# A change to a kernel

A Trainium2 kernel in raw Bass. Each change is traced through the code before it is run; then its result is given, and at the end why.

## The inputs

From the reference program:

~~~python
kernel_name = 'mk_sandwich_d4_jaxref_r8_8b810b'
~~~

The reference program's inputs, by name, type and shape:

~~~text
L0_attn_x: float32 [8, 256, 128]
L0_attn_W_in: float32 [128, 416]
L0_attn_conv_k: float32 [4, 1, 160]
L0_attn_theta: float32 [1, 1, 32, 4, 8]
L0_attn_decay_slopes: float32 [28]
L0_attn_anchor_slopes: float32 [4]
L0_attn_score_scale: float32 [32]
L0_attn_W_re: float32 [4, 4]
L0_attn_W_im: float32 [4, 4]
L0_attn_norm_scale: float32 [8]
L0_attn_W_out: float32 [128, 128]
L0_ffn_w1: float32 [8, 512, 128]
L0_ffn_w2: float32 [8, 128, 256]
L0_ffn_router_w: float32 [8, 128]
L1_attn_Wqkv: float32 [384, 128]
L1_attn_bqkv: float32 [384]
L1_attn_Wout: float32 [128, 128]
L1_attn_bout: float32 [128]
L1_ffn_Wr: float32 [8, 128]
L1_ffn_W1: float32 [8, 128, 512]
L1_ffn_b1: float32 [8, 512]
L1_ffn_W2: float32 [8, 512, 128]
L1_ffn_b2: float32 [8, 128]
L2_attn_W_attn: float32 [128, 384]
L2_attn_W_proj: float32 [128, 128]
L2_ffn_ln1_weight: float32 [128]
L2_ffn_ln1_bias: float32 [128]
L2_ffn_ln2_weight: float32 [128]
L2_ffn_ln2_bias: float32 [128]
L2_ffn_qkv_weight: float32 [192, 128]
L2_ffn_proj_weight: float32 [128, 128]
L2_ffn_router_weight: float32 [128, 8]
L2_ffn_moe_w1: float32 [8, 128, 256]
L2_ffn_moe_w2: float32 [8, 256, 128]
L3_attn_Wc_down: float32 [128, 64]
L3_attn_Wq_up: float32 [64, 128]
L3_attn_Wkv_up: float32 [64, 16]
L3_attn_Wc_proj: float32 [128, 128]
L3_ffn_w_gate: float32 [16, 128]
L3_ffn_w1_e: float32 [16, 64, 128]
L3_ffn_w3_e: float32 [16, 64, 128]
L3_ffn_w2_e: float32 [16, 128, 64]
L3_ffn_w1_s: float32 [128, 128]
L3_ffn_w3_s: float32 [128, 128]
L3_ffn_w2_s: float32 [128, 128]
~~~

## The kernel

This version passes the check below. Parts that the changes do not touch are left out, as marked.

~~~python
from contextlib import ExitStack
import numpy as np
import concourse.bass as bass
from concourse import mybir
ALU = mybir.AluOpType
ACT = mybir.ActivationFunctionType
AX = mybir.AxisListType
F32 = mybir.dt.float32
BF16 = mybir.dt.bfloat16
POOL_GROUPS = 3
P = 128
NB, L = 8, 256
T = L // P
D = 128
# ... lines 15 to 28 left out
SLOT = 64
# ... lines 30 to 46 left out
PACKS = {
    "const": Pack([("ident", P), ("rank8", 64), ("rank16", 256), ("rank4", 16), ("decay_pos", L)]),
# ... lines 49 to 61 left out
PACKS_BF = {"cbf": Pack([("ident", P), ("mask_q", 384), ("mask_k", 384), ("before", P), ("ones", P)])}
def block_program(nc, x, packs, packs_bf, out):
    ctx = ExitStack()
    with ctx:
# ... lines 66 to 74 left out
        X = sb("X", [P, NB * T, D])
        H1 = sb("H1", [P, NB * T, D])
        h = sb("h", [P, T, D])
        hT = sb("hT", [P, L])
# ... lines 79 to 102 left out
        QS, KS = sb("QS", [P, T * NH, SLOT], BF16), sb("KS", [P, T * NH, SLOT], BF16)
        QT, KT = sb("QT", [P, NH // 2, L], BF16), sb("KT", [P, NH // 2, L], BF16)
# ... lines 105 to 110 left out
        turned = lambda b: b[:].rearrange("p m d -> p (m d)").bitcast(BF16).rearrange("p (b q) -> p b q", q=L)
        QTs, KTs = (QT[:], turned(wA)), (KT[:], turned(wB))
        QSs = (QS[:], flat2[:, 0:T * NH * SLOT // 2].bitcast(BF16).rearrange("p (n s) -> p n s", s=SLOT))
# ... lines 114 to 143 left out
        sc2 = sb("sc2", [P, T * NH, NB])
        ex2 = sb("ex2", [P, T * NH, NB])
        mx2, sm2 = sb("mx2", [P, T * NH]), sb("sm2", [P, T * NH])
        ao, aoT = sb("ao", [P, T * NH, HD]), sb("aoT", [P, L])
        PS = ctx.enter_context(nc.psum_tensor("PS", [P, 8, 512], F32))
# ... lines 149 to 154 stand in the diff
        ROUTE_AT = {L0_FFN: 3, L1_FFN: 2, L3_FFN: 1}
        EXP_AT = {L0_FFN: 4, L1_FFN: 1, L3_FFN: 1}
        x_rest = sem("x_rest")
        x_in, w_in, wb_in, st_out = sem("x_in"), {n: sem("in_" + n) for n in PACKS}, sem("in_cbf"), sem("st_out")
        consts, cbf_ready, second_sets = sem("consts"), sem("cbf_ready"), sem("second_sets")
        pool_turn, dve_turn = sem("pool_turn"), sem("dve_turn")
        hd_stat, hd_rstd, hd_h, hd_tr, hd_hT = (sem("hd_" + n) for n in ("stat", "rstd", "h", "tr", "hT"))
        tl_stat, tl_rstd = sem("tl_stat"), sem("tl_rstd")
        y_ready, x_done = sem("y_ready"), sem("x_done")
        a_w, a_soft, a_z, a_lg, a_p, a_u, a_red, a_trig, a_pp, a_ab, a_pr, a_sum, a_arg, a_yT = (
            sem("a_" + n) for n in "w soft z lg p u red trig pp ab pr sum arg yT".split())
        AT = {l: {n: sem(f"t{l}_{n}") for n in (own + " qkv tr m st pt pv ot otr o oT oTs").split()}
              for l, own in ((L1_ATTN, "ld ks qs kq va s mx mtr mev"), (L2_ATTN, "ld ks qs kq va pn"),
                             (L3_ATTN, "ld ks qs kq va s mx mtr mev lat lats"))}
# ... lines 169 to 175 left out
        head0, k = {}, 0
# ... lines 177 to 190 left out
        LOADS = {L1_ATTN: 2, L2_ATTN: 2, L3_ATTN: 1}
# ... lines 192 to 203 left out
        def within(i, u_off):
            return not isinstance(i, int) or 0 <= i + u_off < NB
        def split_keys(engine, l):
            nk = KEY_HEADS[l]
            kn = slice(0, T * NH, NH) if nk == 1 else slice(0, T * NH)
            cur, dst = kf[:, 0:T * nk], KS[:].rearrange("p n (s d) -> p n s d", d=HD)[:, kn]
# ... lines 210 to 218 left out
            if nk == 1:
                engine.tensor_copy(KS[:, 1:T * NH:NH, 0:PARTS], KS[:, 0:T * NH:NH, 0:PARTS])
                engine.drain()
            engine.sem_inc(AT[l]["ks"], 1)
        def split_queries(engine, l, par):
# ... lines 224 to 233 left out
            engine.sem_inc(AT[l]["qs"], 1)
# ... lines 235 to 251 left out
        def _(sp):
            xt = x.rearrange("b (t p) d -> p (b t) d", p=P)
            first = 2 * T
            sp.dma_start(X[:, 0:first, :], xt[:, 0:first, :]).then_inc(x_in, 16)
            for n in PACKS:
                sp.dma_start(W[n][:], packs[n]).then_inc(w_in[n], 16)
                if n == "l0a":
                    sp.dma_start(X[:, first:, :], xt[:, first:, :]).then_inc(x_rest, 16)
# ... lines 260 to 263 left out
            sp.dma_start(yt[:, 0:early_tiles, :], X[:, 0:early_tiles, :]).then_inc(st_out, 16)
            sp.wait_ge(x_done, 1 + tails)
            sp.dma_start(yt[:, early_tiles:, :], X[:, early_tiles:, :]).then_inc(st_out, 16)
            sp.wait_ge(st_out, 32)
        @block.gpsimd
        def _(pool):
            def rstd(stat, ready, count, mv, ve, rs):
                pool.wait_ge(stat, count)
# ... lines 272 to 274 left out
            def head_rstd(count):
                rstd(hd_stat, hd_rstd, count, hmv, hve, hrs)
            def tail_rstd(count):
                rstd(tl_stat, tl_rstd, count, tmv, tve, trs)
# ... lines 279 to 284 left out
            pool.memset(QS[:], 0.0)
            pool.memset(KS[:], 0.0)
# ... lines 287 to 292 left out
            pool.memset(KS[:, :, PARTS:PARTS + AUG], -1.0)
            pool.memset(VA[:, :, :, HD:HD + 1], 1.0)
            pool.drain().then_inc(consts, 1)
            for l in run:
                if own_head(l):
                    head_rstd(head0[l] + 1)
                if l in (L1_ATTN, L3_ATTN):
                    a, nk = AT[l], KEY_HEADS[l]
                    def values_for(u, par):
                        pool.wait_ge(a["ld"], (u + 1) * LOADS[l])
# ... lines 303 to 307 left out
                    def one(i, par):
                        if within(i, 1):
                            values_for(i + 1, 1 - par)
                        if within(i, 2):
                            head_rstd(i + (head0[l] + 4))
                            pool.wait_ge(a["ld"], (i + 3) * LOADS[l])
# ... lines 314 to 320 left out
                        if within(i, -1):
                            tail_rstd(i + tail0[l])
                    head_rstd(head0[l] + 2)
                    iterations(pool, l, one)
                    continue
                if l == L2_ATTN:
                    a = AT[l]
                    def values_for(u, par):
                        pool.wait_ge(a["ld"], (u + 1) * LOADS[l])
# ... lines 330 to 332 left out
                        pool.tensor_copy(VA[:, :, :, 0:HD],
                                         vfs[par].rearrange("p (t a) d -> p t a d", t=T)).then_inc(a["va"], 1)
                    def one(i, par):
                        if within(i, 1):
                            pool.wait_ge(a["ld"], (i + 2) * LOADS[l])
# ... lines 338 to 349 stand in the diff
                    iterations(pool, l, one)
                    continue
                if l == L2_FFN:
                    def inner_rstd(u):
                        rstd(m_st, m_rs, u + 1, nmv, nve, nrs)
                    def products(u):
                        mine = range(T * NG - POOL_GROUPS, T * NG)
                        pool.wait_ge(m_ld, u + 1)
# ... lines 358 to 368 left out
                    head_rstd(head0[l] + 2)
                    for i in range(NB - 1):
# ... lines 371 to 373 left out
                        head_rstd(i + (head0[l] + 3))
# ... lines 375 to 377 left out
                if l in FF:
                    head_rstd(head0[l] + 2)
# ... lines 380 to 386 left out
                    with pool.Fori(0, NB - 1) as i:
                        tail_rstd(i + (tail0[l] + 1))
                        head_rstd(i + (head0[l] + 3))
                    tail_rstd(NB + tail0[l])
                    continue
                with pool.Fori(0, NB) as i:
                    if l == L0_ATTN:
                        for c in range(CHUNKS):
# ... lines 395 to 401 left out
                            if c == 1:
                                head_rstd(i + (head0[l] + 2))
                    tail_rstd(i + (tail0[l] + 1))
        @block.scalar
        def _(act):
# ... lines 407 to 419 stand in the diff
                    head_copy(l, head0[l] + 1, plain=True)
                if l == L0_ATTN:
                    act.wait_ge(w_in["l0a"], 16)
                    act.activation(slope[:, 0:1], w("l0a", "slope"), ACT.Abs)
                    act.drain()
# ... lines 425 to 451 left out
                    def unit(i, more):
# ... lines 453 to 458 left out
                        head_copy(l, i + (head0[l] + 2))
# ... lines 460 to 473 left out
                elif l in (L1_ATTN, L3_ATTN):
                    a = AT[l]
                    width, ntr, half = (2 * L if l == L1_ATTN else 384), COPIES[l], NH // 4
                    def latent(u):
                        act.wait_ge(a["lat"], u + 1)
                        act.activation(latT[:], PS[0:64, 7, 0:L], ACT.Copy).then_inc(a["lats"], 1)
                    def parts_copy(u, n, dst, bank=7):
                        act.wait_ge(a["tr"], u * ntr + (n + 1))
                        act.activation(dst, PSB[:, bank, 0:dst.shape[1] * L].rearrange("p (a b) -> p a b", b=L),
                                       ACT.Copy).then_inc(a["kq"], 1)
                    def maxima_copy(u, k, par):
                        act.wait_ge(a["mtr"], u * 2 + (k + 1))
                        act.activation(QTs[par][:, k * half:(k + 1) * half, :],
                                       PSB[:, 7, :].rearrange("p (a b) -> p a b", b=L), ACT.Copy).then_inc(a["mev"], 1)
                    def outputs(u):
                        act.wait_ge(a["pv"], u * QUADS + QUADS)
                        act.activation(OT, PS[:, 4:6, :].rearrange("p a b -> p (a b)"), ACT.Copy).then_inc(a["ot"], 1)
                    def outputs_copy(u):
                        act.wait_ge(a["oT"], u + 1)
                        act.activation(oT[:], PS[:, 6, L:2 * L], ACT.Copy).then_inc(a["oTs"], 1)
# ... lines 494 to 499 left out
                    def one(i, par):
                        A, M, B, D = within(i, 0), within(i, 1), within(i, 2), within(i, -1)
                        lo, hi = slice(0, half), slice(half, 2 * half)
                        for k in range(NH):
                            if k == 0 and B and l == L3_ATTN:
                                latent(i + 2)
                            if k < NH - AHEAD and A:
# ... lines 507 to 509 left out
                            if k == 2 and A:
# ... lines 511 to 513 left out
                            if k == 6 and B and l == L1_ATTN:
                                parts_copy(i + 2, 0, KTs[par][:, lo])
                            if k == 8 and B:
                                parts_copy(i + 2, ntr - 3, QTs[par][:, lo])
                            if k == 9 and B:
                                head_copy(l, i + (head0[l] + 4))
                            if k == 11 and M:
                                maxima_copy(i + 1, 0, 1 - par)
                            if k == 13 and B:
                                parts_copy(i + 2, ntr - 2, KTs[par][:, 0:1] if l == L3_ATTN else KTs[par][:, hi])
                            if k == 15 and A:
                                outputs(i)
                            if k == 15 and B:
                                parts_copy(i + 2, ntr - 1, QTs[par][:, hi])
# ... lines 528 to 530 left out
                    head_copy(l, head0[l] + 2)
                    if l == L1_ATTN:
                        parts_copy(0, 0, KT[:, 0:half], 2)
                    parts_copy(0, ntr - 3, QT[:, 0:half], 0)
                    iterations(act, l, one)
                elif l == L2_ATTN:
                    a, half = AT[l], NH // 4
                    lo, hi = slice(0, half), slice(half, 2 * half)
                    def parts_copy(u, n, dst, bank=7):
                        act.wait_ge(a["tr"], u * 4 + (n + 1))
                        act.activation(dst, PSB[:, bank, :].rearrange("p (a b) -> p a b", b=L),
                                       ACT.Copy).then_inc(a["kq"], 1)
                    def outputs(u):
                        act.wait_ge(a["pv"], u * QUADS + QUADS)
                        act.activation(OT, PS[:, 4:6, :].rearrange("p a b -> p (a b)"), ACT.Copy).then_inc(a["ot"], 1)
                    def outputs_copy(u):
                        act.wait_ge(a["oT"], u + 1)
                        act.activation(oT[:], PS[:, 6, L:2 * L], ACT.Copy).then_inc(a["oTs"], 1)
# ... lines 549 to 556 left out
                        act.activation(pair(PG[p]), PS[:, b:b + 2, 0:384], ACT.Relu, scale=SM_SCALE)\
                           .then_inc(a["pt"], 1)
                    def one(i, par):
                        A, B, D = within(i, 0), within(i, 1), within(i, -1)
                        for p in range(NH // 2):
                            if A:
# ... lines 563 to 581 stand in the diff
                elif l == L2_FFN:
                    f = FF[l]
                    act.wait_ge(w_in["l2f"], 16)
                    def inner_copy(u):
                        act.wait_ge(m_tr, u + 1)
                        act.activation(n1T[:], PS[:, 1, 0:L], ACT.Identity, scale=w("l2f", "ln1w"),
# ... lines 588 to 591 left out
                    def short_copy(u):
                        act.wait_ge(m_aT, u + 1)
                        act.activation(aoT[:], PS[:, 1, 0:L], ACT.Copy).then_inc(m_aTs, 1)
# ... lines 595 to 604 left out
                    head_copy(l, head0[l] + 2)
# ... lines 606 to 608 left out
                    for i in range(NB - 1):
# ... lines 610 to 615 left out
                        head_copy(l, i + (head0[l] + 3))
# ... lines 617 to 620 left out
                else:
# ... lines 622 to 633 left out
                    with act.Fori(0, NB) as i:
                        for c in range(n_chunks):
# ... lines 636 to 648 left out
                            if l == L3_FFN and c == 0:
                                act.wait_ge(f["cn"], i + 1)
                                for t in range(T):
                                    ins = act.activation(cwx[:, t, :, :],
                                                         cwn[:, t].unsqueeze(2).to_broadcast([P, E16, F16]), ACT.Copy)
                                ins.then_inc(f["c"], 1)
                            if c == HEAD_AT[l]:
                                act.wait_ge(hd_tr, i + (head0[l] + 2))
                                act.activation(hN[:], TR, ACT.Copy).then_inc(f["hn"], 1)
                                if l == L1_FFN:
                                    act.drain()
                                    act.activation(hT[:], hN[:], ACT.Copy).then_inc(hd_hT, 1)
                            if c == EXP_AT[l]:
                                gate_exp(i + 1)
                        if l != L1_FFN:
                            act.activation(hT[:], hN[:], ACT.Copy).then_inc(hd_hT, 1)
        @block.tensor
# ... lines 666 to 675 stand in the diff
            for l in run:
                if own_head(l):
                    pe.wait_ge(hd_h, head0[l] + 1)
                    if head0[l]:
                        pe.wait_ge(hd_hT, head0[l])
                    for t in range(T):
                        ins = pe.transpose(TR[:, t * P:(t + 1) * P], h[:, t, :], ident)
# ... lines 683 to 687 left out
                def unit_ready(i):
                    pe.wait_ge(hd_hT, i + (head0[l] + 1))
                def y_free(i):
                    pe.wait_ge(x_done, i + (tail0[l] + 1))
                if l == L0_ATTN:
# ... lines 693 to 695 left out
                    def convolve(u):
                        pe.wait_ge(hd_hT, u + (head0[l] + 1))
                        for dst, wt in ((PS[:, 0, 0:L], wkc), (PS[:, 7, L:2 * L], wsc)):
                            for j in range(TAPS - 1, -1, -1):
                                back = TAPS - 1 - j
                                ins = pe.matmul(dst[:, back:L], wt[:, j, :], hT[:, 0:L - back],
                                                start=back == 0, stop=back == TAPS - 1)
                        ins.then_inc(a_z, 1)
                    def factors(u, c):
                        pe.wait_ge(a_pr, u * CHUNKS + (c + 1))
                        for g, wt in ((0, wA), (1, wB)):
                            for m in range(CHUNK_M):
                                ins = pe.matmul(PS[:, 1 + 2 * (c % 2) + g, m * L:(m + 1) * L],
                                                wt[:, c * CHUNK_M + m, :], hT[:], start=True, stop=True)
                        ins.then_inc(a_ab, 1)
                    def sums(u, c):
                        pe.wait_ge(a_pr, u * CHUNKS + (c + 3))
                        for b in (cb, sbuf):
                            for m in range(CHUNK_M):
                                first = c == 0 and m == 0 and b is cb
                                last = c == CHUNKS - 1 and m == CHUNK_M - 1 and b is sbuf
                                ins = pe.matmul(PS[:, 5, 0:L], ident, b[:, c, m], start=first, stop=last)
                        ins.then_inc(a_sum, 1)
                    def unit(i, more):
# ... lines 720 to 725 left out
                        head_transpose(l, i)
# ... lines 727 to 739 left out
                elif l in (L1_ATTN, L3_ATTN):
# ... lines 741 to 744 left out
                    def project(u, t, bank=7):
                        ins = pe.matmul(PS[:, bank, 0:3 * D], hT[:, t * P:(t + 1) * P], w(name, "wqkv"),
                                        start=True, stop=True)
                        ins.then_inc(a["qkv"], 1)
                    def project_down(u):
                        pe.matmul(PS[0:64, 7, 0:L], w(name, "down"), hT[:], start=True, stop=True).then_inc(a["lat"], 1)
# ... lines 751 to 757 left out
                    def parts_transpose(src, pairs, bank=7):
                        for b, pair in enumerate(pairs):
                            for t in range(T):
                                s = t * NH + 2 * pair
                                ins = pe.transpose(PSB[:, bank, b * L + t * P:b * L + (t + 1) * P],
                                                   src[:, s:s + 2, :].rearrange("p a b -> p (a b)"), identb)
                        return ins
                    def keys_transpose(u, pairs, bank=7):
                        pe.wait_ge(a["ks"], u + 1)
                        parts_transpose(KS[:], pairs, bank).then_inc(a["tr"], 1)
                    def queries_transpose(u, pairs, par, bank=7):
                        pe.wait_ge(a["qs"], u + 1)
                        parts_transpose(QSs[par], pairs, bank).then_inc(a["tr"], 1)
                    def maxima_transpose(u, k, par):
                        pe.wait_ge(a["m"], u * 2 + (k + 1))
                        parts_transpose(QSs[par], range(k * half, (k + 1) * half)).then_inc(a["mtr"], 1)
# ... lines 774 to 776 left out
                    def max_block(hh, t, par):
                        b, r = 2 + hh % 2, 64 * (hh % 2)
                        o = slice(0, P) if causal and t == 0 else slice(P, 384) if causal else slice(t * L, (t + 1) * L)
                        return pe.matmul(PS[:, b, o], QTs[par][r:r + PARTS, hh // 2, t * P:(t + 1) * P],
                                         KTs[par][r:r + PARTS, 0 if causal else hh // 2, 0:o.stop - o.start],
# ... lines 782 to 789 left out
                    def step(i, k, par, for_maximum, u, hh, upar):
                        first = isinstance(i, int) and i == -1
                        if for_maximum:
                            if k == 0:
                                pe.wait_ge(a["kq"], (i + 1) * ntr + (ntr if first else FIRST_HALF[l]))
                            if k == NH // 2:
                                pe.wait_ge(a["kq"], (i + 2) * ntr)
# ... lines 797 to 816 left out
                    def values(u, g, par):
                        pe.wait_ge(a["pt"], u * NH + (g + 1) * HG)
                        if g == 0:
                            pe.wait_ge(a["va"], u + 1)
                            if not isinstance(u, int) or u > 0:
                                pe.wait_ge(a["o"], u)
                        at = (g % 2) * L
                        for kt in range(T):
                            q0 = P if causal and kt == 1 else 0
                            for j in range(HG):
                                hh = g * HG + j
                                ins = pe.matmul(PS[j * VW:(j + 1) * VW, 4 + g // 2, at + q0:at + L],
                                                VAs[par][:, kt, 0 if causal else hh, :],
                                                P8[:, hh % 8, kt * L:(kt + 1) * L - q0],
                                                start=kt == 0, stop=kt == 1,
                                                tile_position=(0, j * VW), skip_group_check=True)
                        ins.then_inc(a["pv"], 1)
                    def outputs_transpose(u):
                        pe.wait_ge(a["ot"], u + 1)
                        for n in range(T * NH // HG):
                            ins = pe.transpose(PS[:, 4 + n // 4, (n % 4) * P:(n % 4 + 1) * P],
                                               OT[:, n * P:(n + 1) * P], ident)
                        ins.then_inc(a["otr"], 1)
# ... lines 840 to 850 left out
                    def one(i, par):
                        A, M, B, D = within(i, 0), within(i, 1), within(i, 2), within(i, -1)
                        for k in range(NH):
# ... lines 854 to 859 left out
                            if k == 0 and B:
                                pe.wait_ge(hd_hT, i + (head0[l] + 3))
                                pe.wait_ge(a["kq"], (i + 2) * ntr)
# ... lines 863 to 866 left out
                            if k == 1 and B:
                                if l == L1_ATTN:
                                    pe.wait_ge(a["ld"], (i + 2) * LOADS[l] + 1)
# ... lines 870 to 872 left out
                            if k == 2 and A:
                                if B:
                                    pe.wait_ge(a["ld"], (i + 3) * LOADS[l])
                                else:
                                    pe.wait_ge(a["kq"], NB * ntr)
# ... lines 878 to 887 left out
                            if k == 6 and B and l == L1_ATTN:
                                if A:
                                    pe.wait_ge(a["mev"], 2 * i + 2)
                                else:
                                    pe.wait_ge(a["ld"], (i + 3) * LOADS[l])
                                keys_transpose(i + 2, range(0, half))
                            if k == 8 and B:
                                if l == L1_ATTN:
                                    pe.wait_ge(a["kq"], (i + 2) * ntr + 1)
                                elif A:
                                    pe.wait_ge(a["mev"], 2 * i + 2)
                                else:
                                    pe.wait_ge(a["ld"], (i + 3) * LOADS[l])
                                queries_transpose(i + 2, range(0, half), par)
                            if k == 9 and B:
                                pe.wait_ge(a["kq"], (i + 2) * ntr + (ntr - 2))
                                head_transpose(l, i + 2)
                            if k == 10 and A:
                                values(i, 2, par)
                            if k == 11 and M:
                                if B:
                                    pe.wait_ge(hd_hT, i + (head0[l] + 4))
# ... lines 910 to 912 left out
                            if k == 13 and B:
                                pe.wait_ge(a["mev"], 2 * i + 3)
                                keys_transpose(i + 2, range(half, 2 * half) if l == L1_ATTN else range(1))
                            if k == 14 and A:
                                values(i, 3, par)
                            if k == 15 and B:
                                pe.wait_ge(a["kq"], (i + 2) * ntr + (ntr - 1))
# ... lines 920 to 923 left out
                    if l == L1_ATTN:
                        project(0, 0, 6)
                        project(0, 1)
# ... lines 927 to 929 left out
                    pe.wait_ge(a["ld"], LOADS[l])
                    head_transpose(l, 0)
                    lo, hi = range(0, half), range(half, 2 * half)
                    if l == L1_ATTN:
                        keys_transpose(0, lo, 2)
                        queries_transpose(0, lo, 0, 0)
                        keys_transpose(0, hi, 3)
                    else:
                        queries_transpose(0, lo, 0, 0)
                        keys_transpose(0, range(1), 3)
                    queries_transpose(0, hi, 0, 1)
                    iterations(pe, l, one)
                elif l == L2_ATTN:
                    a, name, half = AT[l], "l2a", NH // 4
                    def project(u, t, bank=7):
                        pe.matmul(PS[:, bank, 0:3 * D], hT[:, t * P:(t + 1) * P], w(name, "wqkv"),
                                  start=True, stop=True).then_inc(a["qkv"], 1)
                    def parts_transpose(src, pairs, bank=7):
                        for b, pair in enumerate(pairs):
                            for t in range(T):
                                s = t * NH + 2 * pair
                                ins = pe.transpose(PSB[:, bank, b * L + t * P:b * L + (t + 1) * P],
                                                   src[:, s:s + 2, :].rearrange("p a b -> p (a b)"), identb)
                        ins.then_inc(a["tr"], 1)
                    def score_block(hh, t, b, par):
                        r = 64 * (hh % 2)
                        q0 = P if t == 1 else 0
                        return pe.matmul(PS[:, b, t * L:(t + 1) * L - q0], KTs[par][r:r + PARTS, hh // 2, t * P:(t + 1) * P],
                                         QTs[par][r:r + PARTS, hh // 2, q0:L], start=False, stop=True,
                                         skip_group_check=True)
                    def scores(u, p, par):
                        if p == 0:
                            pe.wait_ge(a["kq"], u * 4 + 4)
# ... lines 963 to 972 left out
                    def values(u, g):
                        pe.wait_ge(a["m"], u * (NH // 2) + (2 * g + 2))
                        if g == 0:
                            pe.wait_ge(a["va"], u + 1)
                            if not isinstance(u, int) or u > 0:
                                pe.wait_ge(a["o"], u)
                        at = (g % 2) * L
                        for n, slots in enumerate((PG, PN)):
                            for kt in range(T):
                                q0 = P if kt == 1 else 0
                                for j in range(HG):
                                    hh = g * HG + j
                                    c = 384 * (hh % 2) + kt * L
                                    ins = pe.matmul(PS[j * VW:(j + 1) * VW, 4 + g // 2, at + q0:at + L],
                                                    VA[:, kt, hh, :], slots[hh // 2][:, c:c + L - q0],
                                                    start=n == 0 and kt == 0, stop=n == 1 and kt == 1,
                                                    tile_position=(0, j * VW), skip_group_check=True)
                        ins.then_inc(a["pv"], 1)
                    def outputs_transpose(u):
                        pe.wait_ge(a["ot"], u + 1)
                        for n in range(T * NH // HG):
                            ins = pe.transpose(PS[:, 4 + n // 4, (n % 4) * P:(n % 4 + 1) * P],
                                               OT[:, n * P:(n + 1) * P], ident)
                        ins.then_inc(a["otr"], 1)
                    def outputs_back(u):
                        pe.wait_ge(a["o"], u + 1)
                        y_free(u)
                        for t in range(T):
                            ins = pe.transpose(PS[:, 6, L + t * P:L + (t + 1) * P], osb[:, t, :], ident)
# ... lines 1002 to 1005 left out
                            ins = pe.matmul(Y[:, t, :], oT[:, t * P:(t + 1) * P], w(name, "wout"), start=True, stop=True)
                        ins.then_inc(y_ready, 1)
                    lo, hi = range(0, half), range(half, 2 * half)
                    def one(i, par):
                        A, B, C, D = within(i, 0), within(i, 1), within(i, 2), within(i, -1)
# ... lines 1011 to 1059 stand in the diff
                    pe.wait_ge(a["qs"], 1)
                    parts_transpose(QS, lo, 0)
# ... lines 1062 to 1069 stand in the diff
                    pe.wait_ge(w_in["l2f"], 16)
                    pe.sem_inc(f["y"], 2)
                    pe.sem_inc(f["o"], 2)
                    pe.sem_inc(f["oc"], 2)
                    def inner_transpose(u):
                        pe.wait_ge(m_n1, u + 1)
                        for t in range(T):
                            ins = pe.transpose(PS[:, 1, t * P:(t + 1) * P], n1[:, t, :], ident)
# ... lines 1078 to 1084 left out
                    def short_transpose(u):
                        pe.wait_ge(m_ao, u + 1)
                        for t in range(T):
                            ins = pe.transpose(PS[:, 1, t * P:(t + 1) * P],
                                               ao[:, t * NH:(t + 1) * NH, :].rearrange("p a b -> p (a b)"), ident)
# ... lines 1090 to 1096 left out
                    def router(u):
                        pe.wait_ge(hd_hT, u + (head0[l] + 2))
                        for t in range(T):
                            ins = pe.matmul(GATE[:, t, 0:E8], hT[:, t * P:(t + 1) * P], w("l2f", "router"),
# ... lines 1101 to 1109 left out
                    def up(u, c):
                        pe.wait_ge(f["y"], u * E8 + (c + 1))
                        for b in range(2):
                            ins = pe.matmul(PS[:, 2 * (c % 2), b * L:(b + 1) * L],
                                            w("l2f", "w1")[:, (2 * c + b) * P:(2 * c + b + 1) * P], hT[:],
# ... lines 1115 to 1130 left out
                    head_transpose(l, 0)
# ... lines 1132 to 1136 left out
                    with pe.Fori(0, NB - 1) as i:
# ... lines 1138 to 1144 left out
                        head_transpose(l, i + 1)
# ... lines 1146 to 1155 left out
                else:
# ... lines 1157 to 1170 left out
                    router(hT)
# ... lines 1172 to 1245 left out
        def _(dve):
            def head_stats(src, u):
                for t in range(T):
                    dve.bn_stats(hst[:, t, :], src[:, bass.ds(u * T + t, 1), :].rearrange("p a b -> p (a b)"))
                dve.drain()
                for t in range(T):
                    ins = dve.bn_aggr(hmv[:, t, :], hst[:, t, :])
                ins.then_inc(hd_stat, 1)
            def head_norm(src, u, count):
                dve.wait_ge(hd_tr, count - 1)
                dve.wait_ge(hd_rstd, count)
                for t in range(T):
                    ins = dve.tensor_scalar(h[:, t, :], src[:, bass.ds(u * T + t, 1), :].rearrange("p a b -> p (a b)"),
                                            hmv[:, t, 0:1], hrs[:, t:t + 1], ALU.subtract, ALU.mult)
                ins.then_inc(hd_h, 1)
# ... lines 1261 to 1321 left out
            for l in run:
# ... lines 1323 to 1418 left out
                elif l in (L1_ATTN, L3_ATTN):
# ... lines 1420 to 1424 left out
                    def load_ready(u, par):
                        if not isinstance(u, int) or u > 0:
                            dve.wait_ge(a["qs"], u)
                            dve.wait_ge(a["ks"], u)
                        if not isinstance(u, int) or u > 1:
                            dve.wait_ge(a["va"], u - 1)
                    def load_qkv(u, t, par, bank=7):
                        dve.wait_ge(a["qkv"], u * LOADS[l] + (t + 1))
                        at = 0
                        for dst, width in ((qf[:], D), (kf[:], nk * HD), (vfs[par], nk * HD)):
                            flat = dst.rearrange("p n d -> p (n d)")
                            if l == L1_ATTN:
                                ins = dve.tensor_tensor(flat[:, t * width:(t + 1) * width], PS[:, bank, at:at + width],
                                                        w(name, "bqkv")[:, at:at + width], ALU.add)
                            else:
                                ins = dve.tensor_copy(
                                    flat[:, 0:T * width].rearrange("p (t f) -> p t f", t=T),
                                    PS[:, 7, 0:T * (D + 2 * HD)].rearrange("p (t f) -> p t f", t=T)[:, :, at:at + width])
                            at += width
                        ins.then_inc(a["ld"], 1)
                    def parts_copy(n, dst, bank):
                        dve.wait_ge(a["tr"], n + 1)
                        dve.tensor_copy(dst, PSB[:, bank, 0:dst.shape[1] * L].rearrange("p (a b) -> p a b", b=L))\
                           .then_inc(a["kq"], 1)
                    def maximum(u, hh):
                        dve.wait_ge(a["s"], u * NH + (hh + 1))
                        keys = L if l == L1_ATTN else P
                        dve.tensor_reduce(mx[:, hh, 0:nm],
                                          PS[:, 2 + hh % 2, 0:nm * keys].rearrange("p (t k) -> p t k", t=nm),
                                          AX.X, ALU.max).then_inc(a["mx"], 1)
# ... lines 1455 to 1489 left out
                    def one(i, par):
                        M, B, D_ = within(i, 1), within(i, 2), within(i, -1)
                        nxt = (i + 3) % NB
                        for k in range(NH):
                            if M:
                                maximum(i + 1, k)
                            if k == 0 and B:
                                head_stats(X, nxt)
                            if k < LOADS[l] and B:
                                if k == 0:
                                    load_ready(i + 2, par)
                                load_qkv(i + 2, k, par)
# ... lines 1502 to 1505 left out
                            if k == 4 and B:
                                head_norm(X, nxt, i + (head0[l] + 4))
# ... lines 1508 to 1515 left out
                    head_stats(X, 1)
                    load_qkv(0, 0, 0, 6)
                    if l == L1_ATTN:
                        load_qkv(0, 1, 0)
# ... lines 1520 to 1522 left out
                    head_norm(X, 1, head0[l] + 2)
                    parts_copy(ntr - 2, KT[:, 0:1] if l == L3_ATTN else KT[:, half:], 3)
                    parts_copy(ntr - 1, QT[:, half:], 1)
                    iterations(dve, l, one)
                elif l == L2_ATTN:
                    a, half = AT[l], NH // 4
                    def load_qkv(u, t, par, bank=7):
                        if t == 0 and (not isinstance(u, int) or u > 0):
                            dve.wait_ge(a["qs"], u)
                        if t == 0 and (not isinstance(u, int) or u > 1):
                            dve.wait_ge(a["va"], u - 1)
                        dve.wait_ge(a["qkv"], u * LOADS[l] + (t + 1))
                        at = slice(t * NH, (t + 1) * NH)
                        dve.tensor_copy(qf[:, at], PS[:, bank, 0:D].rearrange("p (a d) -> p a d", d=HD))
                        dve.tensor_copy(kf[:, at], PS[:, bank, D:2 * D].rearrange("p (a d) -> p a d", d=HD))
                        dve.tensor_scalar(vfs[par][:, at], PS[:, bank, 2 * D:3 * D].rearrange("p (a d) -> p a d", d=HD),
                                          1e-3, None, ALU.mult).then_inc(a["ld"], 1)
                    def parts_copy(n, dst, bank):
                        dve.wait_ge(a["tr"], n + 1)
                        dve.tensor_copy(dst, PSB[:, bank, :].rearrange("p (a b) -> p a b", b=L)).then_inc(a["kq"], 1)
# ... lines 1543 to 1548 left out
                        ins.then_inc(a["o"], 1)
                    def weights(u, p):
                        dve.wait_ge(a["pn"], u * (NH // 2) + (p + 1))
                        dve.scalar_tensor_tensor(PN[p], PN[p], 2.0, PN[p], ALU.is_le, ALU.mult)
                        dve.wait_ge(a["pt"], u * (NH // 2) + (p + 1))
                        dve.scalar_tensor_tensor(PG[p], PG[p], 0.01, PG[p], ALU.add, ALU.mult).then_inc(a["m"], 1)
                    def one(i, par):
                        A, B, C, D_ = within(i, 0), within(i, 1), within(i, 2), within(i, -1)
                        nxt = (i + 2) % NB
                        for p in range(NH // 2):
# ... lines 1559 to 1576 stand in the diff
                    load_qkv(0, 1, 0)
                    dve.drain()
                    split_keys(dve, l)
                    split_queries(dve, l, 0)
                    head_norm(X, 1, head0[l] + 2)
# ... lines 1582 to 1588 stand in the diff
                    flat = lambda a: a.rearrange("p a b -> p (a b)")
                    def x_stats(u):
                        for t in range(T):
                            dve.bn_stats(xst[:, t, :], flat(X[:, bass.ds(u * T + t, 1), :]))
                        dve.drain()
# ... lines 1594 to 1596 left out
                    def hidden_state(count, u):
                        dve.wait_ge(m_xrs, count)
                        for t in range(T):
                            dve.tensor_scalar(flat(H1[:, bass.ds(u * T + t, 1), :]), flat(X[:, bass.ds(u * T + t, 1), :]),
# ... lines 1601 to 1609 left out
                    def inner_norm(count, u):
                        dve.wait_ge(m_rs, count)
# ... lines 1612 to 1626 left out
                    def short_scores(u):
# ... lines 1628 to 1632 left out
                        dve.tensor_reduce(short(sc2, u).rearrange("p (n q) s -> p n (q s)", q=4),
                                          prod[:, :, 0:4 * ns * HD].rearrange("p n (c d) -> p n c d", d=HD), AX.X, ALU.add)
                        dve.drain()
                    def short_less_max(u):
                        sc = short(sc2, u)
                        dve.tensor_reduce(mx2[:], sc, AX.X, ALU.max)
                        dve.drain()
                        dve.tensor_tensor(sc, sc, mx2[:].unsqueeze(2).to_broadcast([P, T * NH, u + 1]), ALU.subtract).then_inc(m_sc, 1)
                    def short_values(u):
                        dve.wait_ge(m_ex, u + 1)
                        ns = u + 1
                        dve.tensor_reduce(sm2[:], short(ex2, u), AX.X, ALU.add)
# ... lines 1645 to 1649 left out
                        dve.tensor_reduce(ao[:].rearrange("p (n q) d -> p n (q d)", q=4),
                                          prod[:, :, 0:4 * HD * ns].rearrange("p n (c s) -> p n c s", s=ns), AX.X, ALU.add)
# ... lines 1652 to 1659 left out
                    def choose(u):
                        gate_share(f, u, cw)
                        top(cw[:, :, 0:E8], E8, 2, cw[:, :, 0:E8], rank[:, :, 0:E8], w("const", "rank8"))
                        dve.tensor_reduce(gsm[:], cw[:, :, 0:E8], AX.X, ALU.add)
# ... lines 1664 to 1709 left out
                    for i in range(NB - 1):
                        u, nxt = i + 1, (i + 2) % NB
# ... lines 1712 to 1966 left out
~~~

## The check

Each version is built for the chip and then run in the instruction-level simulator with its race detector on. The run must end, and the outputs must be finite and agree with the reference within bounds. A version can fail by a data race, a semaphore race, a deadlock, NaN or inf, wrong values, a read of memory that it has not written, or a refusal by the build. The simulator fills memory that was never written with NaN and refuses most reads of bytes that still belong to an earlier tile.

## Change 1, to the kernel above

~~~diff
--- before.py
+++ after.py
@@ -149,6 +149,7 @@
         PSB = PS[:].bitcast(BF16)
         Y = PS[:, 6, 0:L].rearrange("p (t d) -> p t d", t=T)
         TR = PS[:, 7, 0:L]
+        TR_L2A = PS[:, 6, L:2 * L]
         GATES = {l: PS[:, b, o:o + T * E16].rearrange("p (t e) -> p t e", t=T)
                  for l, b, o in ((L0_FFN, 6, 0), (L1_FFN, 4, 0), (L2_FFN, 6, 0), (L3_FFN, 7, L))}
         HEAD_AT = {L0_FFN: 2, L1_FFN: 1, L3_FFN: 1}
@@ -338,12 +339,11 @@
                             pool.wait_ge(a["tr"], (i + 1) * COPIES[l])
                             pool.sem_inc(pool_turn, 1)
                             split_keys(pool, l)
+                            head_rstd(i + (head0[l] + 3))
                         if within(i, 0):
                             values_for(i, par)
                         if within(i, 1):
                             split_queries(pool, l, 0)
-                        if within(i, 1):
-                            head_rstd(i + (head0[l] + 3))
                         if within(i, -1):
                             tail_rstd(i + tail0[l])
                     head_rstd(head0[l] + 2)
@@ -407,13 +407,13 @@
             def warm(func):
                 act.drain()
                 act.activation(warm_t[:], one_c[:], func)
-            def head_copy(l, count, plain=False):
+            def head_copy(l, count, plain=False, turned=TR):
                 act.wait_ge(hd_tr, count)
                 if l == L2_FFN and not plain:
                     act.activation(hT[:], TR, ACT.Identity, scale=w("l2f", "ln2w"),
                                    bias=w("l2f", "ln2b")).then_inc(hd_hT, 1)
                 else:
-                    act.activation(hT[:], TR, ACT.Copy).then_inc(hd_hT, 1)
+                    act.activation(hT[:], turned, ACT.Copy).then_inc(hd_hT, 1)
             act.wait_ge(consts, 1)
             for l in run:
                 if own_head(l):
@@ -563,19 +563,18 @@
                                 weigh(i, p)
                             if p == 1 and D:
                                 outputs(i - 1)
-                            if p == 1 and B:
+                            if p == 3 and B:
                                 parts_copy(i + 1, 0, KTs[1 - par][:, lo])
-                            if p == 2 and B:
-                                parts_copy(i + 1, 1, KTs[1 - par][:, hi])
-                            if p == 3 and B:
-                                parts_copy(i + 1, 2, QTs[1 - par][:, lo])
                             if p == 4 and D:
                                 outputs_copy(i - 1)
                             if p == 4 and B:
+                                parts_copy(i + 1, 1, KTs[1 - par][:, hi])
+                            if p == 5 and B:
+                                parts_copy(i + 1, 2, QTs[1 - par][:, lo])
+                            if p == 6 and B:
+                                head_copy(l, i + (head0[l] + 3), turned=TR_L2A)
                                 parts_copy(i + 1, 3, QTs[1 - par][:, hi])
-                            if p == 5 and B:
-                                head_copy(l, i + (head0[l] + 3))
-                    head_copy(l, head0[l] + 2)
+                    head_copy(l, head0[l] + 2, turned=TR_L2A)
                     parts_copy(0, 0, KT[:, lo], 2)
                     parts_copy(0, 2, QT[:, lo], 0)
                     iterations(act, l, one)
@@ -666,10 +665,10 @@
         def _(pe):
             ident = w("const", "ident")
             identb = w("cbf", "ident")
-            def head_transpose(l, i):
+            def head_transpose(l, i, turned=TR):
                 pe.wait_ge(hd_h, i + (head0[l] + 2))
                 for t in range(T):
-                    ins = pe.transpose(TR[:, t * P:(t + 1) * P], h[:, t, :], ident)
+                    ins = pe.transpose(turned[:, t * P:(t + 1) * P], h[:, t, :], ident)
                 ins.then_inc(hd_tr, 1)
             pe.wait_ge(w_in["const"], 16)
             pe.sem_inc(x_done, 1)
@@ -1011,49 +1010,48 @@
                         for p in range(NH // 2):
                             if A:
                                 scores(i, p, par)
+                            if p == 0 and B:
+                                pe.wait_ge(a["ld"], (i + 1) * LOADS[l] + 1)
+                                project(i + 1, 1)
                             if p == 1 and D:
                                 values(i - 1, 3)
-                            if p == 1 and B:
+                            if p == 2 and D:
+                                outputs_transpose(i - 1)
+                            if p == 3 and A:
+                                values(i, 0)
+                            if p == 3 and B:
                                 pe.wait_ge(a["ld"], (i + 2) * LOADS[l])
                                 pe.wait_ge(a["ks"], i + 2)
                                 parts_transpose(KS, lo)
-                            if p == 2 and D:
-                                outputs_transpose(i - 1)
-                            if p == 2 and B:
-                                pe.wait_ge(a["kq"], (i + 1) * 4 + 1)
-                                parts_transpose(KS, hi)
-                            if p == 3 and A:
-                                values(i, 0)
-                            if p == 3 and B:
-                                pe.wait_ge(a["kq"], (i + 1) * 4 + 2)
-                                pe.wait_ge(a["qs"], i + 2)
-                                parts_transpose(QS, lo)
                             if p == 4 and D:
                                 outputs_back(i - 1)
                             if p == 4 and B:
-                                pe.wait_ge(a["kq"], (i + 1) * 4 + 3)
-                                parts_transpose(QS, hi)
+                                pe.wait_ge(a["kq"], (i + 1) * 4 + 1)
+                                parts_transpose(KS, hi)
                             if p == 5 and D:
                                 project_out(i - 1)
                             if p == 5 and A:
                                 values(i, 1)
                             if p == 5 and B:
-                                pe.wait_ge(a["kq"], (i + 1) * 4 + 4)
-                                head_transpose(l, i + 1)
-                            if p == 6 and C:
-                                pe.wait_ge(hd_hT, i + (head0[l] + 3))
-                                project(i + 2, 0)
+                                pe.wait_ge(a["kq"], (i + 1) * 4 + 2)
+                                pe.wait_ge(a["qs"], i + 2)
+                                parts_transpose(QS, lo)
+                            if p == 6 and B:
+                                head_transpose(l, i + 1, TR_L2A)
+                                pe.wait_ge(a["kq"], (i + 1) * 4 + 3)
+                                parts_transpose(QS, hi)
                             if p == 7 and A:
                                 values(i, 2)
                             if p == 7 and C:
-                                pe.wait_ge(a["ld"], (i + 2) * LOADS[l] + 1)
-                                project(i + 2, 1)
+                                pe.wait_ge(a["kq"], (i + 1) * 4 + 4)
+                                pe.wait_ge(hd_hT, i + (head0[l] + 3))
+                                project(i + 2, 0)
                     pe.wait_ge(w_in[name], 16)
                     unit_ready(0)
                     project(0, 0, 6)
                     project(0, 1)
                     pe.wait_ge(a["ld"], LOADS[l])
-                    head_transpose(l, 0)
+                    head_transpose(l, 0, TR_L2A)
                     pe.wait_ge(a["ks"], 1)
                     parts_transpose(KS, lo, 2)
                     parts_transpose(KS, hi, 3)
@@ -1062,8 +1060,6 @@
                     parts_transpose(QS, hi, 1)
                     pe.wait_ge(hd_hT, head0[l] + 2)
                     project(1, 0)
-                    pe.wait_ge(a["ld"], LOADS[l] + 1)
-                    project(1, 1)
                     iterations(pe, l, one)
                 elif l == L2_FFN:
                     f, GATE = FF[l], GATES[l]
@@ -1559,18 +1555,19 @@
                             if A:
                                 weights(i, p)
                             if p == 0 and B:
+                                load_qkv(i + 1, 1, 1 - par)
                                 head_stats(X, nxt)
                             if p == 1 and D_:
                                 normalise(i - 1)
-                            if p == 3 and B:
+                            if p == 4 and B:
                                 head_norm(X, nxt, i + (head0[l] + 3))
                             if p == 5 and D_:
                                 dve.wait_ge(y_ready, i + res0[l])
                                 tail_stats(Y)
-                            if p >= 6 and C:
-                                load_qkv(i + 2, p - 6, par)
                             if p == 6 and D_:
                                 tail_add(l, i - 1, Y)
+                            if p == 7 and C:
+                                load_qkv(i + 2, 0, par)
                     dve.wait_ge(w_in["l2a"], 16)
                     head_stats(X, 1)
                     load_qkv(0, 0, 0, 6)
@@ -1582,7 +1579,6 @@
                     parts_copy(1, KT[:, half:], 3)
                     parts_copy(3, QT[:, half:], 1)
                     load_qkv(1, 0, 1)
-                    load_qkv(1, 1, 1)
                     iterations(dve, l, one)
                 elif l == L2_FFN:
                     f, GATE = FF[l], GATES[l]
~~~

### Trace

1. The hunks in order.
- `TR_L2A = PS[:, 6, L:2 * L]`: new view, bank 6, fp32 columns 256..511.
- Pool, L2_ATTN: `head_rstd(i + head0 + 3)` moves up behind `split_keys` (`hd_stat`, `hd_rstd`).
- Act `head_copy` gains `turned`.
- Act loop: `parts_copy` n=0..3 move to p=3,4,5,6. `head_copy` moves to p=6; it and the prologue copy read TR_L2A (`tr`, `kq`, `hd_tr`, `hd_hT`).
- PE `head_transpose` gains `turned`.
- PE loop: `project(i+1, 1)` at p=0; parts transposes (bank 7) at p=3..6; `head_transpose` into bank 6 at p=6; `project(i+2, 0)` at p=7. The prologue `head_transpose` goes to bank 6.
- PE prologue: `project(1, 1)` and its `ld` wait are removed.
- DVE loop: `load_qkv(i+1, 1)` at p=0, `head_norm` at p=4, `load_qkv(i+2, 0)` at p=7.
- DVE prologue: `load_qkv(1, 1, 1)` is removed.

2. Who uses bank 6 in this layer? `Y = PS[:, 6, 0:L]` is written by `project_out` and read by DVE `tail_stats(Y)` and `tail_add(l, i - 1, Y)`. Columns 256..511 are written by `outputs_back` and read by `outputs_copy`, and are now also TR_L2A. The Trainium skill, "PSUM — Partial Sum Buffer", states that two engines on one bank and quadrant at once collide, even at disjoint columns and even read against read. All these accesses span 128 partitions, so every cross-engine pair in bank 6 needs an order.

3. Counts of `ld` and `qkv`, with LOADS = 2. Loads still run in the order (0,0), (0,1), (1,0), (1,1), (2,0) and so on. If i = -1 were a trip, `project(0, 1)` would run twice. The unchanged prologue already does the parts transposes of unit 0, which are B work of i = -1, so trips start at i = 0. The body of `iterations` is left out.
- i=0, p=0: PE waits `ld >= 3`, met by prologue load (1,0), then writes bank 7. DVE waits `qkv >= 4`.
- i=0, p=3: PE waits `ld >= 4` before the transpose into bank 7.
- i=0, p=7: `project(2,0)` waits `kq >= 8`, the last copy out of bank 7.
- i=3: `ld >= 9` is load (4,0) from trip 2, p=7, and `kq >= 20` guards p=7.
- i=6: B holds and C does not. `ld >= 15`, then 16. Trip 7 has neither.
Each bank 7 writer follows the increment of the previous reader.

4. Does `hT` get overwritten before `project(i+1, 1)` reads it? For i=0, `hT` holds unit 1 from the prologue copy. The next write is `head_copy` at p=6, which waits `hd_tr >= head0+3`. PE raises that after its p=3 wait `ld >= 4`, which follows `qkv >= 4`, the completion of that projection. This is ordered. `project(i+2, 0)` keeps `pe.wait_ge(hd_hT, i + (head0[l] + 3))`.

5. `qf` and `kf` against the pool splits. Load (i+2, 0) waits `qs >= i+2`, raised by `split_queries` after `split_keys` on the pool. Load (i+1, 1) is followed by the pool's `ld >= (i+2)*2`. Parity: (i+2, 0) writes `vfs[par]`, and in the next trip `1 - par` names the same buffer for t=1. The halves match.

6. Can the moved waits form a cycle? Pool trip i waits `ld`, then `hd_stat`. Both come from DVE p=0, after `weights(i, 0)`. `values_for(i)` now sits behind them; PE needs `va` only at p=3. DVE `head_norm` at p=4 needs `hd_rstd`, already given, and `hd_tr >= i+head0+2` from the previous trip. PE p=6 needs `hd_h`, which DVE raises at p=4 after `weights(i, 4)`, fed by `scores(i, 4)`. Act p=6 waits `hd_tr` and then `tr`, in PE's issue order. All the printed edges point backward in p or stay within one p.

7. Prologue on bank 6. `project(0, 0, 6)` writes columns 0..383. `head_transpose(l, 0, TR_L2A)` follows `ld >= 2`, so DVE has finished reading them. `outputs_back(0)` in trip 1 comes after `hd_hT >= head0+2` and `head0+3`. No overlap here.

8. TR_L2A against `outputs_copy` on the same bytes, trip i ≥ 1. Act reads the bytes at p=4 and raises `oTs`. PE writes them at p=6. Between them PE passes `kq >= (i+1)*4+2`, raised by the copy Act issues after `outputs_copy`, and `project_out`, which consumes `oT` and whose waits are left out. This pair is probably covered through `oTs`. The next `outputs_back` follows the `hd_hT` wait at p=7 of trips with C. In trip 6 C is false. In trip 7 `scores(7, 0)` waits `kq >= 32`, raised by the copy issued after `head_copy` on Act.

9. TR_L2A against DVE's reads of Y, trip i=1. PE p=5: `project_out(0)` writes Y and raises `y_ready`. DVE p=5: `dve.wait_ge(y_ready, i + res0[l])`, then `tail_stats(Y)`; DVE p=6: `weights(1, 6)`, then `tail_add(l, 0, Y)`. PE p=6: `scores(1, 6)`, then `head_transpose(l, 2, TR_L2A)` writes bank 6. Does that transpose wait for DVE's reads?
- Its own wait is `hd_h >= head0+3+...`, precisely `i+1+head0+2 = head0+4`, raised by `head_norm` at DVE p=4, before `tail_stats`.
- `values(1, 1)` waits `m >= 8+4`, from `weights(1, 3)`.
- `kq` and `qs` come from Act and pool work that depends on DVE p=0 only.
- `y_free` appears only in `outputs_back`.
- The waits of `scores` for p > 0 are left out. `weights(1, 6)` needs `pn` and `pt` from `weigh(1, 6)`, downstream of `scores(1, 6)`, so `scores(1, 6)` cannot wait on anything DVE does from p=6 on.
So `tail_add(0)` at DVE p=6 comes after `scores(1, 6)`, and the transpose also comes right after `scores(1, 6)`. No printed wait orders either before the other. PE writes columns 256..511 of bank 6 while DVE reads columns 0..255.

10. Act `head_copy` at p=6 reads bank 6 after `weigh(i, 6)` and `hd_tr`. DVE runs `weights(i, 6)`, released by that same `weigh`, and then `tail_add` on Y. `tail_add` does not wait `hd_hT` in any printed line, and `head_copy` does not wait `x_done`. This is a second unordered pair on bank 6, ScalarE read against VectorE read. Before the change TR lay in bank 7, and bank 6's upper half was guarded by `y_free(u)`.

11. Legality: fp32 transposes of 128 columns inside one bank, and an Act copy from PSUM, have the same shapes as with TR. No SBUF is added. The transpose clears written-bits of bank 6, but Y's matmuls are single `start=True, stop=True` groups already finished.

12. Weighing. Counts, parity and `hT` close, and no cycle shows. The unordered bank 6 pairs of steps 9 and 10 exist in every trip 1..6 that has both B and D. The bytes are disjoint, so values may stay right, and the finding depends on the conflict being judged per bank, which the check names. The forecast is a PSUM bank conflict first met in trip 1 of L2_ATTN, between `head_transpose(l, 2, TR_L2A)` and `tail_stats(Y)` or `tail_add`.

Verdict before the run: it fails with a data race (chance of passing: 24 in 100).

### Result

The version failed with a data race.

~~~text
PsumBankConflict: PSUM bank conflict (core 0): DVE READ(PS) and the earlier PE WRITE(PS) both use PSUM bank 6, partitions 0-31, and nothing orders them: the earlier instruction is PE instruction #2608 and engine DVE is only synchronized with PE instructions through #2576.
Prior Instruction I-5162 :  PE Matmult out=[dt.float32@PS_set+3456:[[4096, 128], [1, 128]]] in=[dt.float32@w_const_set:[[720, 128], [1, 128]], dt.float32@h_set+128:[[256, 128], [1, 128]]] start_tensor_calc=True stop_tensor_calc=True is_transpose=True tile_size=(128, 128) tile_position=(0, 0)  update:S[hd_tr]++1
Current Instruction I-9558 : DVE BNStats wait:S[y_ready]>=R[DVE_tmp_9555] out=[dt.float32@tst_set:[[12, 128], [1, 6]]] in=[dt.float32@PS_set+3072:[[4096, 128], [1, 128]]] 
~~~

## Trying a fix

Steps 9 and 10 found it. PE #2608 is the t=1 half of `TR_L2A` (PS+3456, bank 6); BNStats I-9558 is `tail_stats(Y)` at PS+3072, synchronized through #2576. The transpose must wait for `tail_add`'s `x_done`, which also covers the Act copy behind `hd_tr`.

~~~diff
--- before.py
+++ after.py
@@ -1038,4 +1038,5 @@
                                 parts_transpose(QS, lo)
                             if p == 6 and B:
+                                y_free(i)
                                 head_transpose(l, i + 1, TR_L2A)
                                 pe.wait_ge(a["kq"], (i + 1) * 4 + 3)
~~~

`y_free(i)` waits for the tail of unit i-1, so both DVE reads of Y precede the transpose and its copy. The next Y follows that copy by step 8. `tail_add` needs `scores(i, 6)`, already issued, and likely the pool's `tail_rstd`, fed at DVE p=5, so no cycle shows. Trip 0 waits only for earlier tails. The risk lies in left-out waits of `tail_add` and the splits, or a second fault elsewhere in the reordered loop. Chance of passing: 85 in 100.

The patched version passed the check.

The run confirms that `y_free(i)` orders the reported pair and brings no deadlock; nothing was run on a chip. The patch cures the fault. It gives up the overlap of the transpose, and of the PE work queued behind it, with `tail_add`. That `tail_add` raises `x_done` after its last read of `Y` is likely, since its body is left out. The prologue transpose needs nothing, as it follows `ld`.

## Why change 1 failed

The rule comes from the Trainium skill, "PSUM — Partial Sum Buffer", and the run agrees: two engines must be ordered per bank and quadrant, even at disjoint columns. A chip would be harmed too where the two overlap in time: status 1004 and mostly wrong reads (not run).

In the original kernel `head_transpose` wrote `TR` in bank 7, and `outputs_back` passes `y_free(u)` before writing bank 6.

The trace in hindsight. Step 9 decided it, on step 2's rule; the message names `tail_stats(Y)`, while step 9 closed on `tail_add`.

Step 9, "depends on DVE p=0 only", is false: the second `kq` copy follows `outputs_back`, which waits `a["o"]`, likely raised by `normalise` at p=1. That is still before p=5.

Step 12, "The bytes are disjoint, so values may stay right", does not carry over to a chip: the skill page cited in step 2 reports collisions at disjoint columns and mostly wrong reads. Step 12, "which the check names", is false: the check as printed names a data race and says nothing of banks.

The first result settles that conflicts are judged per bank. Step 10's pair is not reported in it, and the patched version orders that pair through the same wait. Steps 3, 8 and 9 rested on left-out lines: `iterations`, the waits of `project_out`, `scores` and `weigh`.

To carry over. When a change moves a PSUM view into free columns of a bank already in use, list every other engine's access to that bank and quadrant, in the same loop trip and in the trips and prologue it can overlap, and find the waits that order each pair; disjoint columns do not separate them.
